# A change to a kernel

A Trainium2 kernel in raw Bass. Each change is traced through the code before it is run; then its result is given, and at the end why.

## The inputs

From the reference program:

~~~python
kernel_name = 'mk_xattn_ffn_d4_seqx_r8_c1eb67'
~~~

The reference program's inputs, by name, type and shape:

~~~text
x: float32 [4, 256, 256]
ctx_2048: float32 [4, 1601, 256]
pos_BxS2: int32 [4, 1601]
itok_BxS_4096_4607: int32 [4, 256]
L0_xattn_W_qkv: float32 [768, 256]
L0_xattn_W_o: float32 [256, 256]
L0_xattn_beta_q: float32 []
L0_xattn_beta_k: float32 []
L0_xattn_gate: float32 []
L0_xattn_log_tau: float32 []
L0_ffn_W1: float32 [8, 256, 512]
L0_ffn_b1: float32 [8, 512]
L0_ffn_W2: float32 [8, 512, 512]
L0_ffn_b2: float32 [8, 512]
L0_ffn_W3: float32 [8, 512, 256]
L0_ffn_b3: float32 [8, 256]
L0_ffn_Wg: float32 [256, 8]
L0_ffn_bg: float32 [8]
L1_xattn_Wq: float32 [2048, 256]
L1_xattn_Wk: float32 [512, 256]
L1_xattn_Wv: float32 [512, 256]
L1_xattn_Wo: float32 [256, 2048]
L1_xattn_q_norm_w: float32 [128]
L1_xattn_k_norm_w: float32 [128]
L1_ffn_weight: float32 [256, 256]
L1_ffn_scale_weight: float32 [256]
L1_ffn_bias: float32 [256]
L2_xattn_q_w: float32 [256, 256]
L2_xattn_q_b: float32 [256]
L2_xattn_k_w: float32 [256, 256]
L2_xattn_k_b: float32 [256]
L2_xattn_v_w: float32 [256, 256]
L2_xattn_v_b: float32 [256]
L2_xattn_k_img_w: float32 [256, 256]
L2_xattn_k_img_b: float32 [256]
L2_xattn_v_img_w: float32 [256, 256]
L2_xattn_v_img_b: float32 [256]
L2_xattn_o_w: float32 [256, 256]
L2_xattn_o_b: float32 [256]
L2_xattn_norm_q_w: float32 [256]
L2_xattn_norm_k_w: float32 [256]
L2_xattn_norm_k_img_w: float32 [256]
L2_ffn_Wg: float32 [256, 8]
L2_ffn_W1: float32 [8, 256, 352]
L2_ffn_W3: float32 [8, 256, 352]
L2_ffn_W2: float32 [8, 352, 256]
L2_ffn_sw1: float32 [256, 352]
L2_ffn_sw3: float32 [256, 352]
L2_ffn_sw2: float32 [352, 256]
L3_xattn_Wq: float32 [256, 2048]
L3_xattn_Wk: float32 [256, 512]
L3_xattn_Wv: float32 [256, 512]
L3_xattn_Wo: float32 [2048, 256]
L3_xattn_q_norm_w: float32 [128]
L3_xattn_k_norm_w: float32 [128]
L3_ffn_w_gate: float32 [256, 8]
L3_ffn_w_gate_up: float32 [8, 256, 256]
L3_ffn_w_down: float32 [8, 128, 256]
L3_ffn_w_sh_gate_up: float32 [256, 1024]
L3_ffn_w_sh_down: float32 [512, 256]
~~~

## The kernel

This version passes the check below. Parts that the changes do not touch are left out, as marked.

~~~python
from contextlib import ExitStack
import concourse.bass as bass
import numpy as np
from concourse import mybir
from concourse.alu_op_type import AluOpType as ALU
F32 = mybir.dt.float32
F32R = mybir.dt.float32r
I32 = mybir.dt.int32
U32 = mybir.dt.uint32
ACT = mybir.ActivationFunctionType
AX = mybir.AxisListType
P = 128
B, S, D = 4, 256, 256
CTX = 1601
CTXP = CTX + 1
DC = D // P
QT = S // P
TT = B * QT
CTILES = -(-CTX // P)
CLAST = CTX - (CTILES - 1) * P
TOPK_CTX = 54
# ... lines 22 to 24 left out
class Step:
    def __init__(self, eng, sem):
        self.eng, self.sem, self.n = eng, sem, 0
    def __call__(self, ins):
        self.n += 1
        ins.then_inc(self.sem, 1)
        self.eng.wait_ge(self.sem, self.n)
class Stage:
# ... lines 33 to 39 left out
    def sb(self, name, shape, dt=F32):
        return self.ctx.enter_context(self.nc.sbuf_tensor(f"{self.name}_{name}", shape, dt))
    def sem(self, name):
        s = self.ctx.enter_context(self.nc.semaphore(f"{self.name}_{name}"))
        self.sems.append(s)
        return s
# ... lines 46 to 52 left out
def make_constants(nc, m, load_first, load_weights):
    with Stage(nc, "const") as st:
        made = st.sem("made")
# ... lines 56 to 76 left out
def norm_block(nc, st, m, x_sb, zt_hi, zt_lo, tiles, x_src, sems, scratch, extra_loads=(), name="norm"):
# ... lines 78 to 82 left out
    with nc.Block(name=name) as block:
# ... lines 84 to 92 left out
        def _(dve):
            step = Step(dve, dstep)
# ... lines 95 to 135 left out
def memory_attention(nc, m, w):
    CH = [(a, min(a + 512, CTXP)) for a in range(0, CTXP, 512)]
    ROUNDS = -(-TOPK_CTX // 8)
    AT = (TOPK_CTX - 1) % 8
    TURN = [(c, t0, min(t0 + 4, CTILES)) for t0 in range(0, CTILES, 4) for c in range(DC)]
    NT = len(TURN)
    PT = [(t0, min(t0 + 4, CTILES)) for t0 in range(0, CTILES, 4)]
    FULL = (CTILES - 1) * P
    ITEMS = ([("CX", 0), ("CX", 1), ("NX", 0), ("CX", 2), ("CX", 3)] + [("Q", o) for o in range(DC)]
# ... lines 145 to 150 stand in the diff
        stats, mv, rstd, z = (st.sb("stats", [P, QT, 6]), st.sb("mv", [P, QT, 2]), st.sb("rstd", [P, 2, QT]),
                              st.sb("z", [P, QT, D]))
        rows = [st.sb(f"rows{i}", [P, CTILES, D]) for i in range(3)]
        wf = st.sb("wf", [P, 2, DC * D])
        wr = [st.sb(f"wr{i}", [P, 2, DC * D], F32R) for i in range(2)]
        minus_r = st.sb("minus_r", [P, P], F32R)
        knob = st.sb("knob", [P, 12])
        qt = [st.sb(f"qt{i}", [P, DC, S], F32R) for i in range(2)]
# ... lines 159 to 165 stand in the diff
        ot = [st.sb(f"ot{i}", [P, DC, S], F32R) for i in range(2)]
        wq_in, wo_in, knobs_in, x_in, xs_in, ct_out = [st.sem(n) for n in "wq_in wo_in knobs_in x_in xs_in ct_out".split()]
        rows_in = [st.sem(f"rows_in{i}") for i in range(B)]
# ... lines 169 to 176 stand in the diff
        coef = knob[:, 11:12]
        def number(b, task):
            return b * NI + ITEMS.index(task)
        def ring(i):
            return 4 if i < NI else 2
        def bank(i):
            return m.ps[:, 4 + i % ring(i), :]
        def parts(task):
            kind, k = task
            if kind == "CX":
                c, t0, t1 = TURN[k]
                a, e = t0 * P, min(t1 * P, CTX)
# ... lines 189 to 192 left out
        def load_first(sp):
# ... lines 194 to 198 left out
            sp.dma_start(rows[0][0:CLAST, CTILES - 1, :], w["ctx"][0, FULL:CTX, :]).then_inc(rows_in[0], 16)
# ... lines 200 to 206 left out
        with nc.Block(name="a0_all") as block:
            @block.sync
            def _(sp):
                def load_rows(b):
# ... lines 211 to 214 left out
                    sp.dma_start(rows[b % 3][0:CLAST, CTILES - 1, :], w["ctx"][b, FULL:CTX, :])\
                      .then_inc(rows_in[b], 16)
                def store(b):
                    sp.wait_ge(item_free, number(b, ("CX", NT - 1)) + 1)
# ... lines 219 to 229 left out
                sp.wait_ge(ct_out, 32 * B)
            @block.tensor
            def _(pe):
                def turn(b, task):
                    kind, k = task
                    i = number(b, task)
                    if i >= ring(i):
                        pe.wait_ge(item_free, i - ring(i) + 1)
# ... lines 238 to 258 left out
                    else:
                        pe.wait_ge(w_lo, 1)
                        pe.wait_ge(item_free, number(b, ("NX", 0)) + 1)
# ... lines 262 to 267 left out
                    ins.then_inc(item_ready, 1)
                def rest(b, task):
                    i = number(b, task)
                    (hi, _lo), width = parts(task)
                    if i == NI:
# ... lines 273 to 276 left out
                    pe.wait_ge(item_hi, i + 1)
                    pe.matmul(bank(i)[:, 0:width], minus_r[:, :], hi, start=False, stop=True, skip_group_check=True)\
                      .then_inc(item_rest, 1)
                def items(b):
                    for j, task in enumerate(ITEMS):
                        if b >= 2 and j == LATE:
                            project(b - 2, 1)
                        turn(b, task)
                        if b and j:
                            rest(b, ITEMS[j - 1])
                    if b:
                        rest(b, ITEMS[-1])
                def scores(b, q):
                    if QT * b + q:
                        pe.wait_ge(raw_ok, QT * b + q)
                    elif b == 0:
                        pe.wait_ge(zeroed, 2)
                    for k, (a, e) in enumerate(CH):
                        n = 0
                        if q == 0:
                            pe.wait_ge(item_free, max(number(b, ("Q", DC - 1)), number(b, ("CX", DC * (k + 1) - 1))) + 1)
                        for c in range(DC):
                            for s, v in HALVES:
                                ins = pe.matmul(m.ps[:, k, 0:e - a], qt[s][:, c, q * P:(q + 1) * P],
                                                ct[v][:, c, a:e], start=(n == 0), stop=(n == 3 * DC - 1))
                                n += 1
# ... lines 303 to 309 stand in the diff
                        elif j:
                            pe.wait_ge((o_lo, y_done)[k], j)
                        for t in range(t0, t1):
                            r = P if t < CTILES - 1 else CLAST
                            ins = pe.transpose(m.ps[0:r, 6 + k % 2, (t - t0) * P:(t - t0 + 1) * P],
                                               expd[:, q, t * P:t * P + r], m.ident[:, :])
# ... lines 316 to 334 left out
                items(0)
                scores(0, 0)
                scores(0, 1)
                for b in range(B):
                    if b + 1 < B:
                        items(b + 1)
# ... lines 341 to 344 left out
                    if b + 1 < B:
                        scores(b + 1, 0)
                    project(b, 0)
                    if b + 1 < B:
# ... lines 349 to 351 left out
                project(B - 1, 1)
            @block.scalar
            def _(act):
                def high(b, task):
                    i = number(b, task)
                    (hi, _lo), width = parts(task)
                    act.wait_ge(item_ready, i + 1)
                    if task == ("CX", 0) and b:
                        act.wait_ge(ct_out, 32 * b)
                    act.activation(hi, bank(i)[:, 0:width], ACT.Copy).then_inc(item_hi, 1)
                def low(b, task):
                    i = number(b, task)
# ... lines 364 to 371 stand in the diff
                    if b:
                        low(b, ITEMS[-1])
                def keep(b, q):
# ... lines 375 to 388 stand in the diff
                        r = P if t1 < CTILES else CLAST
                        act.wait_ge(pt_turned, j * len(PT) + k + 1)
                        act.activation(pt[0:r, t0:t1, q * P:(q + 1) * P],
                                       m.ps[0:r, 6 + k % 2, 0:(t1 - t0) * P]
# ... lines 393 to 399 left out
                act.activation(knob[:, 4:5], knob[:, GATE:GATE + 1], ACT.Exp, scale=-1.0).then_inc(kact, 1)
                act.activation(knob[:, 5:6], knob[:, TAU:TAU + 1], ACT.Exp).then_inc(kact, 1)
                act.wait_ge(wq_in, 16)
                act.wait_ge(coef_ok, 1)
                act.activation(wf[:, 0, :], wf[:, 0, :], ACT.Copy, scale=coef).then_inc(w_scaled, 1)
                act.wait_ge(w_scaled, 1)
                act.activation(wr[0][:, 0, :], wf[:, 0, :], ACT.Copy).then_inc(w_hi, 1)
                items(0)
# ... lines 408 to 420 stand in the diff
                    if b + 1 < B:
                        keep(b + 1, 0)
                        keep(b + 1, 1)
                    take_weights(b, 1)
                    take_output(b, 1)
            @block.gpsimd
# ... lines 427 to 436 stand in the diff
                def row_stats(b):
                    for q in range(QT):
                        ins = dve.bn_stats(stats[:, q, :], m.x[:, QT * b + q, :])
                    step(ins)
# ... lines 441 to 444 left out
                def normalise(b):
                    dve.wait_ge(rstd_ok, b + 1)
                    if b:
                        dve.wait_ge(item_ready, number(b - 1, ("NX", 0)) + 1)
                    for q in range(QT):
# ... lines 450 to 472 stand in the diff
                                      m.ps[:, 6, 0:D].rearrange("p (c n) -> p c n", c=DC),
                                      ot[0][:, :, q * P:(q + 1) * P].bitcast(F32), ALU.subtract)\
# ... lines 475 to 480 stand in the diff
                def first_low(task):
                    i = number(0, task)
                    (hi, lo), width = parts(task)
                    dve.wait_ge(item_hi, i + 1)
                    dve.tensor_tensor(lo, bank(i)[:, 0:width], hi.bitcast(F32), ALU.subtract).then_inc(item_free, 1)
# ... lines 486 to 493 left out
                step(dve.reciprocal(knob[:, 7:8], knob[:, 6:7]))
# ... lines 495 to 506 left out
                for b in range(B):
                    for r in range(ROUNDS):
                        largest(b, 0, r)
                        if r == 0 and b + 1 < B:
# ... lines 511 to 527 stand in the diff
KVH, REP = 4, 4
VW = HD + 1
GROUP_TURNS = {
    True: (
        "PR0 N0 R0 PX0", "Q0 R1 Q1", "RA0", "R2 QN0 KV0 KV1", "NZ0 R3 KV2 OX0 QR0", "OX1 QR1 KV3 QN1 QR2",
# ... lines 533 to 554 left out
GROUPS = B * KVH
# ... lines 556 to 582 left out
def grouped_attention(nc, m, name, w, rope):
    tiles = [(t * P, P if t < CTILES - 1 else CLAST, None) for t in range(CTILES)]
    if rope:
        tiles += [(CTX + q * P, P, q) for q in range(QT)]
    KT = len(tiles)
    NK = CTX + (S if rope else 0)
# ... lines 589 to 592 left out
    JG = NJ // NG
# ... lines 594 to 599 left out
    with Stage(nc, name) as st:
# ... lines 601 to 626 left out
        rsum = st.sb("rsum", [P, JG])
# ... lines 628 to 639 left out
        norm_in, zeroed = st.sem("norm_in"), st.sem("zeroed")
        ct_in = [st.sem(f"ct_in{i}") for i in range(2)]
        pos_in, rows_ok, angles, tab_ok = [st.sem(n) for n in "pos_in rows_ok angles tab_ok".split()]
        (x_in, pre0, pre1, pre2, stored, w_hi, w_lo, dstep, pstep, var_ok, nrstd_ok, z_ok,
         item_ready, item_act, item_free, k_scaled, q_scaled, k_ready, q_normed, r_ready, neg_done, diag_done,
         st_ready, exp_done, seeded, pv_done, o_done, x_done, x_copied) = [st.sem(n) for n in (
             "x_in pre0 pre1 pre2 stored w_hi w_lo dstep pstep var_ok nrstd_ok z_ok "
             "item_ready item_act item_free k_scaled q_scaled k_ready q_normed r_ready neg_done diag_done "
             "st_ready exp_done seeded pv_done o_done x_done x_copied").split()]
        pre = (pre0, pre1, pre2)
        def run(label, turns, attend):
            flat = [task for turn in turns for task in turn]
            items = [t for t in flat if t[0] in ("PX", "NX", "KV", "Q", "KX", "QX", "OX", "Y", "NB")]
            number = {task: i for i, task in enumerate(items)}
            acted = {task: i + 1 for i, task in enumerate(t for t in items if t[0] not in ("PX", "Y", "NB"))}
# ... lines 655 to 681 left out
            with nc.Block(name=label) as block:
                @block.sync
                def _(sp):
                    def load_positions(b):
# ... lines 686 to 688 left out
                        sp.dma_start(pos_i[CTILES - 1:CTILES, 0:CLAST],
                                     w["pos"][b:b + 1, full:CTX]).then_inc(pos_in, 16)
# ... lines 691 to 732 left out
                    def XC(g, _i):
                        b = g // KVH + 1
                        if b < B:
# ... lines 736 to 739 left out
                    def KV(g, t):
                        if g % KVH == KVH - 2 and t == CTILES - 1 and g + KVH < GROUPS:
                            sp.wait_ge(item_ready, number[("KV", g, t)] + 1)
                            load_context(g // KVH + 1, 0)
                            load_context(g // KVH + 1, 1)
                    def PR(g, _i):
                        b = g // KVH + 2
                        if b < B:
# ... lines 748 to 758 left out
                    sp.wait_ge(stored, 16 * (B - 1))
                @block.tensor
                def _(pe):
                    def begin(task):
                        i = number[task]
                        if i >= len(ITEM_BANKS):
                            pe.wait_ge(item_free, i - len(ITEM_BANKS) + 1)
                        return m.ps[:, bank(task), :]
                    def PX(g, _i):
                        out = begin(("PX", g, 0))
                        pe.wait_ge(rows_ok, turn_of_batch(g))
                        pe.transpose(out[:, 0:KT], pos_rows[:, :], m.ident[0:KT, 0:KT]).then_inc(item_ready, 1)
                    def NX(g, i):
# ... lines 772 to 777 left out
                        ins.then_inc(item_ready, 1)
                    def KV(g, t):
# ... lines 780 to 794 left out
                        ins.then_inc(item_ready, 1)
                    def Q(g, q):
# ... lines 797 to 799 left out
                        if g in norms and q == 0:
                            pe.wait_ge(item_free, number[norms[g]] + 1)
# ... lines 802 to 808 left out
                        ins.then_inc(item_ready, 1)
                    def KX(g, k):
# ... lines 811 to 817 left out
                        ins.then_inc(item_ready, 1)
                    def QX(g, k):
# ... lines 820 to 825 left out
                        ins.then_inc(item_ready, 1)
                    def OX(g, k):
# ... lines 828 to 831 left out
                        ins.then_inc(item_ready, 1)
                    def Y(g, q):
# ... lines 834 to 836 left out
                        pe.wait_ge(item_free, number[("OX", g, 1)] + 1)
# ... lines 838 to 845 left out
                        ins.then_inc(item_ready, 1)
                    def R(g, r):
# ... lines 848 to 851 left out
                        if r == 8:
                            pe.wait_ge(item_free, number[("KX", g, len(KB) - 1)] + 1)
# ... lines 854 to 859 left out
                    def NB(g, G):
                        out = begin(("NB", g, G))
                        pe.wait_ge(diag_done, diags[("R", g, 7 if G else 15)])
                        pe.matmul(out, m.ones_r[:, :],
                                  diag[:, G * JG:(G + 1) * JG, :].rearrange("p j n -> p (j n)"),
                                  start=True, stop=True).then_inc(item_ready, 1)
# ... lines 866 to 909 left out
                def _(act):
                    def W(g, k):
                        if loaded(g, k):
                            act.wait_ge(pre[k], 16 * loaded(g, k))
                        if k == 2 and ("Y", g, 1) in number:
                            act.wait_ge(item_ready, number[("Y", g, 1)] + 1)
                        act.activation(wr[k][0][:, :], wf[k][:, :], ACT.Copy).then_inc(w_hi, 1)
                    def begin(task):
                        act.wait_ge(item_ready, number[task] + 1)
# ... lines 919 to 921 left out
                    def KV(g, t):
# ... lines 923 to 927 left out
                        act.activation(square[0:r, i % 4, :], src[0:r, 0:HD], ACT.Square,
                                       accum_out=k_sq[0:r, 0, t:t + 1])
                        act.activation(v_rows[(g + 1) % 2][0:r, t, 0:HD], src[0:r, HD:2 * HD], ACT.Copy)\
                           .then_inc(item_act, 1)
                    def Q(g, q):
# ... lines 933 to 937 left out
                        for h in range(REP):
                            i = q * REP + h
                            ins = act.activation(square[:, 4 + h, :], src[:, h * HD:(h + 1) * HD],
                                                 ACT.Square, accum_out=q_sq[:, 0, i:i + 1])
# ... lines 942 to 952 left out
                    def exp(n):
                        r = tiles[n % KT][1]
                        act.wait_ge(st_ready, n + 1)
                        if n >= 3:
                            act.wait_ge(pv_done, n - 2)
                        act.activation(probs[0:r, n % 3, :], m.ps[0:r, 4 + n % 2, :], ACT.Exp)\
                           .then_inc(exp_done, 1)
                    def seed(n):
                        G, t = divmod(n % T, KT)
                        r = tiles[t][1]
                        if t == 0:
                            act.wait_ge(item_free, number[("NB", n // T if G else n // T - 1, G)] + 1)
# ... lines 965 to 973 left out
                    for n, turn in enumerate(turns):
                        if attend:
                            exp(n)
# ... lines 977 to 982 left out
                def _(pool):
                    step = Step(pool, pstep)
# ... lines 985 to 988 left out
                    def KN(g, c):
# ... lines 990 to 994 left out
                        pool.wait_ge(item_free, number[("KV", g, t1 - 1)] + 1)
# ... lines 996 to 998 left out
                    def QN(g, q):
                        if q == 0:
# ... lines 1001 to 1005 left out
                            pool.wait_ge(item_free, number[("Q", g, QT - 1)] + 1)
# ... lines 1007 to 1009 left out
                    def R(g, r):
# ... lines 1011 to 1014 left out
                        if r in (1, 9) and ("NB", g - 1, 1 if r == 1 else 0) in number:
                            pool.wait_ge(item_ready, number[("NB", g - 1, 1 if r == 1 else 0)] + 1)
# ... lines 1017 to 1040 left out
                def _(dve):
                    step = Step(dve, dstep)
# ... lines 1043 to 1046 left out
                    def begin(task):
                        if task in acted:
                            dve.wait_ge(item_act, acted[task])
                        else:
                            dve.wait_ge(item_ready, number[task] + 1)
                        return m.ps[:, bank(task), :]
                    def low(task, dst, hi, width):
                        src = begin(task)
                        dve.tensor_tensor(dst, src[:, 0:width], hi.bitcast(F32), ALU.subtract)\
                           .then_inc(item_free, 1)
# ... lines 1057 to 1074 left out
                    def KV(g, t):
                        r = tiles[t][1]
                        src = begin(("KV", g, t))
                        dve.tensor_tensor(k_rows[0:r, t, :], src[0:r, 0:HD], kw[0:r, :], ALU.mult)\
                           .then_inc(item_free, 1)
                    def Q(g, q):
                        src = begin(("Q", g, q))
                        dve.tensor_tensor(q_rows[:, q, :, :], src.rearrange("p (h n) -> p h n", h=REP),
                                          qw[:, :].unsqueeze(1).to_broadcast([P, REP, HD]), ALU.mult)\
                           .then_inc(item_free, 1)
# ... lines 1085 to 1128 left out
                    def Y(g, q):
                        src = begin(("Y", g, q))
                        dve.tensor_tensor(x_b[:, q, :], x_b[:, q, :], src[:, 0:D], ALU.add).then_inc(item_free, 1)
                        if g % KVH == 0:
                            dve.wait_ge(item_free, number[("Y", g, q)] + 1)
# ... lines 1134 to 1155 left out
                    def NB(g, G):
# ... lines 1157 to 1159 left out
                        dve.tensor_copy(negb[:, G, :], begin(("NB", g, G))).then_inc(item_free, 1)
                    def outputs(k):
# ... lines 1162 to 1164 left out
                        step(dve.reciprocal(rsum[:, :].unsqueeze(2), o[:, :, HD:VW]))
                        if G == 0 and g:
                            dve.wait_ge(item_free, number[("OX", g, 1)] + 1)
                        dve.tensor_tensor(o_rows[:, G * JG:(G + 1) * JG, :], o[:, :, 0:HD],
                                          rsum[:, :].unsqueeze(2).to_broadcast([P, JG, HD]), ALU.mult)\
# ... lines 1170 to 1178 left out
                    def PX(g, _i):
                        src = begin(("PX", g, 0))
                        step(dve.tensor_copy(pos_f[:, :], src[:, 0:KT]))
                        dve.engine_nop().then_inc(item_free, 1)
# ... lines 1183 to 1224 left out
        with nc.Block(name=f"{name}_last") as block:
            @block.sync
            def _(sp):
                sp.wait_ge(x_done, QT)
                sp.dma_start(m.x[:, (B - 1) * QT:B * QT, :], x_b[:, :, :]).then_inc(stored, 16)
                sp.wait_ge(stored, 16)
            @block.tensor
            def _(pe):
                for k in range(2):
                    for i in range(4):
                        ins = pe.transpose(m.ps[:, 2 + k, i * P:(i + 1) * P], o_rows[:, 4 * k + i, :], m.ident[:, :])
                    ins.then_inc(item_ready, 1)
                pe.wait_ge(item_free, 2)
                for q in range(QT):
# ... lines 1239 to 1246 left out
                    ins.then_inc(item_ready, 1)
            @block.scalar
            def _(act):
                for k in range(2):
                    act.wait_ge(item_ready, k + 1)
                    act.activation(ot[0][:, k * 512:(k + 1) * 512], m.ps[:, 2 + k, :], ACT.Copy).then_inc(item_act, 1)
            @block.vector
            def _(dve):
                for k in range(2):
                    dve.wait_ge(item_act, k + 1)
                    dve.tensor_tensor(ot[1][:, k * 512:(k + 1) * 512], m.ps[:, 2 + k, :],
                                      ot[0][:, k * 512:(k + 1) * 512].bitcast(F32), ALU.subtract).then_inc(item_free, 1)
                for q in range(QT):
                    dve.wait_ge(item_ready, 2 + q + 1)
# ... lines 1261 to 1263 left out
TOK = B * S
# ... lines 1265 to 1269 left out
class FfnBase:
    def __init__(self, st, m):
# ... lines 1272 to 1275 left out
        self.nsem = [st.sem("n_" + n) for n in NORM_SEMS]
    def norm(self, nc, st, m, extra=()):
# ... lines 1278 to 1280 left out
class Gates:
    def __init__(self, st):
        self.wg_f = st.sb("wg_f", [P, DC, NE])
        self.wg = [st.sb(f"wg{i}", [P, DC, NE], F32R) for i in range(2)]
        self.bias = st.sb("gate_bias", [P, NE])
# ... lines 1286 to 1294 left out
def gelu_experts(nc, m, w):
    H = 512
    HC = H // P
    NB, BS = SLOT_BLOCKS, SLOT_BLOCK
# ... lines 1299 to 1306 left out
    with Stage(nc, "f0") as st:
# ... lines 1308 to 1327 left out
        after = st.sb("after", [P, NB, NE])
# ... lines 1329 to 1336 left out
        made, dstep, gate_in, var_ok, rstd_ok, z_ok, z_turned, zt_ok, z_hi, z_lo = [
            st.sem(n) for n in "made dstep gate_in var_ok rstd_ok z_ok z_turned zt_ok z_hi z_lo".split()]
        logits, shifted, exped, hot_ok, const_ok, upto_ok, counted, ranked, of_ok, slot_ok, hot_slots_ok = [
            st.sem(n) for n in ("logits shifted exped hot_ok const_ok upto_ok counted ranked of_ok slot_ok "
                                "hot_slots_ok").split()]
        w_in, sent = m.w_in, m.sent
        z_in = [st.sem(f"z_in{i}") for i in range(2)]
        y_out = [st.sem(f"y_out{i}") for i in range(2)]
        w_hi, w_hi2, w_lo, t_ready, zt_hi, zt_lo, h_ready, hi_done, lo_done, full_done, y_ready, y_done = [
            st.sem(n) for n in ("w_hi w_hi2 w_lo t_ready zt_hi zt_lo h_ready hi_done lo_done full_done y_ready "
                                "y_done").split()]
# ... lines 1348 to 1351 left out
        with nc.Block(name="f0_all") as block:
            @block.gpsimd
            def _(pool):
                def fetch_weights(b):
                    if b >= 3:
                        pool.wait_ge(w_lo, split_no(b - 3, 3))
                        pool.wait_ge(hi_done, U * (b - 2))
                        pool.wait_ge(y_done, BQ * (b - 2))
# ... lines 1360 to 1382 left out
                pool.affine_select(out=upper[:, :], in_=upper[:, :], compare_op=ALU.is_ge, fill=-1.0, base=0,
# ... lines 1384 to 1400 left out
            def _(sp):
# ... lines 1402 to 1407 left out
                sp.dma_start(gates.bias[:, :], w["bg"].partition_broadcast(P)).then_inc(gate_in, 16)
# ... lines 1409 to 1411 left out
                for b in range(NB):
                    if b and b + 2 < NB:
                        load_rows(b + 2)
                    sp.wait_ge(y_done, BQ * (b + 1))
# ... lines 1416 to 1420 left out
            def _(pe):
# ... lines 1422 to 1472 left out
                def third(b):
                    pe.wait_ge(w_lo, split_no(b, 3))
                    for q in range(BQ):
                        if b:
                            pe.wait_ge(y_done, BQ * (b - 1) + q + 1)
# ... lines 1478 to 1518 left out
            def _(act):
                def split(b, part):
                    act.wait_ge(w_in[b % 3], 16 * (b // 3 + 1))
                    if b and part == 0:
                        act.wait_ge(h_ready, U * (b - 1) + HC)
                    elif b and part < 3:
                        act.wait_ge(h_ready, U * b)
                    elif b:
                        act.wait_ge(y_ready, BQ * b)
                    act.activation(wr[0][:, cuts[part]:cuts[part + 1]], wf[:, b % 3, cuts[part]:cuts[part + 1]], ACT.Copy)\
                       .then_inc(w_hi2 if part == 2 else w_hi, 1)
# ... lines 1530 to 1532 left out
                def unit(b, l, o):
# ... lines 1534 to 1537 left out
                    bias = wf[:, b % 3, B12 + HC * l + o:B12 + HC * l + o + 1]
                    act.activation(full[:, u % 3, :], m.ps[:, u % 4, 0:BS], ACT.Gelu, bias=bias).then_inc(full_done, 1)
                    act.activation(h[l][0][:, o, :], m.ps[:, u % 4, 0:BS], ACT.Gelu, bias=bias).then_inc(hi_done, 1)
# ... lines 1541 to 1546 left out
                act.activation(gates.prob[:, :, :], gates.logit[:, :, :], ACT.Exp).then_inc(exped, 1)
# ... lines 1548 to 1571 left out
            def _(dve):
                step = Step(dve, dstep)
# ... lines 1574 to 1588 left out
                def split(b, part):
                    if part == 2:
                        dve.wait_ge(w_hi2, b + 1)
                    else:
                        dve.wait_ge(w_hi, 3 * b + min(part, 2) + 1)
                    cols = slice(cuts[part], cuts[part + 1])
                    dve.tensor_tensor(wr[1][:, cols], wf[:, b % 3, cols], wr[0][:, cols].bitcast(F32), ALU.subtract)\
                       .then_inc(w_lo, 1)
# ... lines 1597 to 1606 left out
                def output(b, q):
# ... lines 1608 to 1610 left out
                    dve.tensor_tensor(yb[:, b % 2, q, :], m.ps[:, 4 + q, 0:D], wf[:, b % 3, B3:B3 + D], ALU.add)\
                       .then_inc(y_done, 1)
# ... lines 1613 to 1631 left out
                step(dve.tensor_tensor(gates.logit[:, :, :], m.ps[:, 4, 0:TT * NE].rearrange("p (t e) -> p t e", e=NE),
                                       gates.bias[:, :].unsqueeze(1).to_broadcast([P, TT, NE]), ALU.add))
# ... lines 1634 to 1638 left out
                step(dve.reciprocal(gates.row[:, 1, :], gates.row[:, 0, :]))
# ... lines 1640 to 1643 left out
                for t in range(TT):
                    ins = dve.max_index(out=gates.index[:, t, :], in_max=gates.top[:, t, :],
                                        in_values=gates.prob[:, t, :])
# ... lines 1647 to 1669 left out
                step(dve.tensor_tensor(after[:, :, :], block_f[:, :].unsqueeze(2).to_broadcast([P, NB, NE]),
                                       by_expert(ends, NB), ALU.is_ge))
# ... lines 1672 to 1717 left out
def scaled_linear(nc, m, w):
    with Stage(nc, "f1") as st:
# ... lines 1720 to 1723 left out
        bias = st.sb("bias", [P, D])
        w_full, w_hi, w_lo, y_ready, y_done, dstep = [
            st.sem(n) for n in ("w_full", "w_hi", "w_lo", "y_ready", "y_done", "dstep")]
        f.norm(nc, st, m, [(flat2(wf[:, :, :]), w["w"]), (scale[:, :], w["scale"].partition_broadcast(P)),
                           (bias[:, :], w["bias"].partition_broadcast(P))])
        with nc.Block(name="f1_linear") as block:
            @block.vector
            def _(dve):
# ... lines 1732 to 1736 left out
                step = Step(dve, dstep)
                step(dve.tensor_tensor(f.x[:, :, :], f.x[:, :, :],
                                       bias[:, :].unsqueeze(1).to_broadcast([P, TT, D]), ALU.add))
                for t in range(TT):
                    dve.wait_ge(y_ready, t + 1)
                    dve.tensor_tensor(f.x[:, t, :], f.x[:, t, :], m.ps[:, t, 0:D], ALU.add).then_inc(y_done, 1)
# ... lines 1743 to 1758 left out
def silu_experts(nc, m, w, out):
# ... lines 1760 to 1763 left out
    with Stage(nc, "f3") as st:
# ... lines 1765 to 1774 left out
        arrived = [st.sem(f"w_in{i}") for i in range(3)]
        wg_in, dstep, var_ok, rstd_ok, z_ok, turned, zt_hi, zt_lo, wg_split, iota_ok = [
            st.sem(n) for n in "wg_in dstep var_ok rstd_ok z_ok turned zt_hi zt_lo wg_split iota_ok".split()]
        logits, taken, shifted, exped, w_hi, w_lo, gu_ready, silu_done, full_done, h_hi, h_lo, y_ready, y_done, moved = [
            st.sem(n) for n in ("logits taken shifted exped w_hi w_lo gu_ready silu_done full_done h_hi h_lo y_ready "
# ... lines 1780 to 1788 left out
        with nc.Block(name="f3_all") as block:
            @block.sync
            def _(sp):
# ... lines 1792 to 1800 left out
                for t in range(0, TT, 2):
                    sp.wait_ge(y_done, TT * NE + t + 2)
# ... lines 1803 to 1805 left out
            def _(pe):
# ... lines 1807 to 1839 left out
                def down(u, hf):
# ... lines 1841 to 1843 left out
                    for t in range(hf * HT, (hf + 1) * HT):
                        if u >= SHARED:
                            pe.wait_ge(y_done, outputs_before(u, t))
# ... lines 1847 to 1865 left out
            def _(act):
# ... lines 1867 to 1870 left out
                def split(u):
                    act.wait_ge(arrived[u % 3], 16 * (u // 3 + 1))
                    if u >= 3:
                        act.wait_ge(gu_ready, 2 * u - 1)
                    act.activation(wr[0][:, u % 3, :], wf[:, u % 3, :], ACT.Copy).then_inc(w_hi, 1)
# ... lines 1876 to 1891 left out
                for i in range(2 * N):
# ... lines 1893 to 1897 left out
                    if i == 1:
                        act.wait_ge(shifted, 1)
                        act.activation(gates.prob[:, :, :], gates.logit[:, :, :], ACT.Exp).then_inc(exped, 1)
# ... lines 1901 to 1903 left out
                def split(u):
                    pool.wait_ge(w_hi, u + 1)
                    pool.tensor_tensor(wr[1][:, u % 3, :], wf[:, u % 3, :], wr[0][:, u % 3, :].bitcast(F32),
                                       ALU.subtract).then_inc(w_lo, 1)
# ... lines 1908 to 1924 left out
            def _(dve):
# ... lines 1926 to 1986 left out
                def outputs(u, hf):
                    for t in range(hf * HT, (hf + 1) * HT):
                        dve.wait_ge(y_ready, TT * (u - SHARED + 1) + (t | 1) + 1)
                        if u >= SHARED:
                            dve.wait_ge(y_done, TT * (u - SHARED) + t + 1)
# ... lines 1992 to 1996 left out
                        ins.then_inc(y_done, 1)
# ... lines 1998 to 2019 left out
def capacity_experts(nc, m, w):
# ... lines 2021 to 2023 left out
    HC = len(SIZES)
# ... lines 2025 to 2028 left out
    with Stage(nc, "f2") as st:
# ... lines 2030 to 2055 left out
        arrived = [st.sem(f"w_in{i}") for i in range(N)]
        expert_in = [st.sem(f"expert_in{i}") for i in range(EPB)]
        wg_in, dstep, var_ok, rstd_ok, z_ok, turned, zt_hi, zt_lo, wg_split, made, const_ok = [
            st.sem(n) for n in "wg_in dstep var_ok rstd_ok z_ok turned zt_hi zt_lo wg_split made const_ok".split()]
        logits, taken, shifted, exped, w_hi, w_lo, gu_ready, silu_done, full_done, h_hi, h_lo, y_ready, y_done = [
            st.sem(n) for n in ("logits taken shifted exped w_hi w_lo gu_ready silu_done full_done h_hi h_lo y_ready "
                                "y_done").split()]
        zr_hi, zr_lo, first_ok, ranked, flat_ok, fb_ready, fb_ok, hot_ok, sent, xd_ok = [
            st.sem(n) for n in "zr_hi zr_lo first_ok ranked flat_ok fb_ready fb_ok hot_ok sent xd_ok".split()]
        e_gate, e_up, e_silu, hid_ok, oe_ready, oe_hi, oe_lo, dt_ok, dt_used, c_ready, c_done = [
            st.sem(n) for n in "e_gate e_up e_silu hid_ok oe_ready oe_hi oe_lo dt_ok dt_used c_ready c_done".split()]
# ... lines 2067 to 2072 left out
        with nc.Block(name="f2_all") as block:
# ... lines 2074 to 2090 left out
            def _(pe):
# ... lines 2092 to 2124 left out
                def down(u, hf):
                    r = SIZES[u]
                    pe.wait_ge(h_lo, 2 * u + hf + 1)
                    for t in range(hf * HT, (hf + 1) * HT):
                        if u * TT + t >= 2:
                            pe.wait_ge(y_done, u * TT + t - 1)
# ... lines 2131 to 2182 left out
                def send_back(e):
                    if e == 0:
                        pe.wait_ge(fb_ok, 1)
                        pe.wait_ge(y_done, N * TT)
# ... lines 2187 to 2233 left out
                def split(u):
                    act.wait_ge(arrived[u], 16)
                    act.activation(wr[0][:, u, :], wf[:, u, :], ACT.Copy).then_inc(w_hi, 1)
# ... lines 2237 to 2287 left out
                def split(u):
                    pool.wait_ge(w_hi, u + 1)
                    pool.tensor_tensor(wr[1][:, u, :], wf[:, u, :], wr[0][:, u, :].bitcast(F32), ALU.subtract)\
                        .then_inc(w_lo, 1)
# ... lines 2292 to 2527 left out
def image_text_attention(nc, m, w):
# ... lines 2529 to 2536 left out
    KT = len(tiles)
# ... lines 2538 to 2558 left out
    with Stage(nc, "a2") as st:
# ... lines 2560 to 2585 left out
        small_in, ct_in, zeroed, w_hi, w_lo, dstep, pstep = [
# ... lines 2587 to 2597 left out
        ox_ready, o_taken, rows_ok, or_ready, or_hi, or_lo, y_ready, y_done, xb_done = [
# ... lines 2599 to 2622 left out
        with nc.Block(name="a2_all") as block:
# ... lines 2624 to 2791 left out
            def _(act):
# ... lines 2793 to 2798 left out
                def SQ(b, t):
# ... lines 2800 to 2808 left out
                    act.activation(square[0:r, n % 2, :], k_rows[0:r, t, :], ACT.Square,
                                   accum_out=sq[0:r, 0, t:t + 1]).then_inc(sq_done, 1)
                def QQ(b, q):
# ... lines 2812 to 2817 left out
                    act.activation(square[:, 2 + q, :], q_rows[:, q, :], ACT.Square,
                                   accum_out=sq[:, 0, KT + q:KT + q + 1]).then_inc(qq_done, 1)
# ... lines 2820 to 2885 left out
            def _(pool):
# ... lines 2887 to 2891 left out
                def inverse(a, e):
                    step(pool.tensor_scalar(sq[:, 1, a:e], sq[:, 0, a:e], 1.0 / D, 1e-6, ALU.mult, ALU.add))
                    return pool.tensor_tensor(sq[:, 2, a:e], sq[:, 1, a:e], m.nhalf[:, 0:1].to_broadcast([P, e - a]),
                                              ALU.pow)
# ... lines 2896 to 3183 left out
~~~

## The check

Each version is built for the chip and then run in the instruction-level simulator with its race detector on. The run must end, and the outputs must be finite and agree with the reference within bounds. A version can fail by a data race, a semaphore race, a deadlock, NaN or inf, wrong values, a read of memory that it has not written, or a refusal by the build. The simulator fills memory that was never written with NaN and refuses most reads of bytes that still belong to an earlier tile.

## Change 1, to the kernel above

~~~diff
--- before.py
+++ after.py
@@ -145,6 +145,7 @@
              + [("CX", k) for k in range(4, NT)])
     NI = len(ITEMS)
     LATE = 5
+    EXP_AT = NI - 3
     with Stage(nc, "a0") as st:
         zt = [st.sb(f"zt{i}", [P, DC, S], F32R) for i in range(2)]
         ct = [st.sb(f"ct{i}", [P, DC, CTXP], F32R) for i in range(2)]
@@ -159,7 +160,8 @@
         negm = st.sb("negm", [P, QT])
         raw = [st.sb(f"raw{i}", [P, QT, CTX]) for i in range(2)]
         work = st.sb("work", [P, CTX])
-        best = st.sb("best", [P, 8])
+        best = st.sb("best", [P, 2, 8])
+        kept = st.sb("kept", [P, CTX])
         expd = st.sb("expd", [P, QT, CTX])
         rsum = st.sb("rsum", [P, 2, QT])
         pt = st.sb("pt", [P, CTILES, S])
@@ -169,8 +171,9 @@
         first_rows = [st.sem(f"first_rows{i}") for i in range(len(PT) - 1)]
         w_scaled, w_hi, w_lo, kact, dstep, zeroed, coef_ok, var_ok, rstd_ok, z_ok = [
             st.sem(n) for n in "w_scaled w_hi w_lo kact dstep zeroed coef_ok var_ok rstd_ok z_ok".split()]
-        item_ready, item_hi, item_rest, item_free, s_ready, raw_ok, neg_ok, exp_ok, mask_ok = [
-            st.sem(n) for n in "item_ready item_hi item_rest item_free s_ready raw_ok neg_ok exp_ok mask_ok".split()]
+        item_ready, item_hi, item_rest, item_free, s_ready, raw_ok, neg_ok, exp_ok, top_ok = [
+            st.sem(n) for n in "item_ready item_hi item_rest item_free s_ready raw_ok neg_ok exp_ok top_ok".split()]
+        pstep, kept_ok, inv_ok = [st.sem(n) for n in "pstep kept_ok inv_ok".split()]
         minus_ok, pt_turned, pt_ok, o_ready, o_hi, o_lo, y_ready, y_done = [
             st.sem(n) for n in "minus_ok pt_turned pt_ok o_ready o_hi o_lo y_ready y_done".split()]
         GATE, TAU, BQ, BK = range(4)
@@ -303,7 +306,7 @@
                     ins.then_inc(s_ready, 1)
                 def turn_weights(b, q):
                     j = QT * b + q
-                    pe.wait_ge(mask_ok, j + 1)
+                    pe.wait_ge(exp_ok, j + 1)
                     for k, (t0, t1) in enumerate(PT):
                         if k >= 2:
                             pe.wait_ge(pt_ok, j * len(PT) + k - 1)
@@ -364,8 +367,10 @@
                     (_hi, lo), width = parts(task)
                     act.wait_ge(item_rest, i - NI + 1)
                     act.activation(lo, bank(i)[:, 0:width], ACT.Copy).then_inc(item_free, 1)
-                def items(b):
+                def items(b, exp_of=None):
                     for j, task in enumerate(ITEMS):
+                        if j == EXP_AT and b:
+                            exp(exp_of, 0)
                         high(b, task)
                         if b and j:
                             low(b, ITEMS[j - 1])
@@ -375,14 +380,17 @@
                     j = QT * b + q
                     act.wait_ge(s_ready, j + 1)
                     if b >= 2:
-                        act.wait_ge(mask_ok, j - 2 * QT + 1)
+                        act.wait_ge(kept_ok, j - 2 * QT + 1)
                     act.activation(raw[b % 2][:, q, :], flat2(m.ps[:, 0:4, :])[:, 0:CTX], ACT.Copy).then_inc(raw_ok, 1)
                 def exp(b, q):
                     j = QT * b + q
                     act.wait_ge(neg_ok, j + 1)
+                    act.wait_ge(kept_ok, j + 1)
                     if b:
                         act.wait_ge(pt_turned, (j - QT + 1) * len(PT))
-                    act.activation(expd[:, q, :], raw[b % 2][:, q, :], ACT.Exp, bias=negm[:, q:q + 1]).then_inc(exp_ok, 1)
+                        act.wait_ge(inv_ok, j - QT + 1)
+                    act.activation(expd[:, q, :], kept[:, :], ACT.Exp, bias=negm[:, q:q + 1],
+                                   accum_out=rsum[:, 0, q:q + 1]).then_inc(exp_ok, 1)
                 def take_weights(b, q):
                     j = QT * b + q
                     for k, (t0, t1) in enumerate(PT):
@@ -408,13 +416,12 @@
                 act.wait_ge(wo_in, 16)
                 act.activation(wr[0][:, 1, :], wf[:, 1, :], ACT.Copy).then_inc(w_hi, 1)
                 keep(0, 0)
-                exp(0, 0)
                 keep(0, 1)
                 for b in range(B):
-                    if b:
+                    if b + 1 < B:
+                        items(b + 1, b)
+                    else:
                         exp(b, 0)
-                    if b + 1 < B:
-                        items(b + 1)
                     take_weights(b, 0)
                     take_output(b, 0)
                     exp(b, 1)
@@ -427,10 +434,25 @@
             def _(pool):
                 for i in range(2):
                     pool.memset(ct[i][:, :, CTX:CTXP].bitcast(F32), 0.0).then_inc(zeroed, 1)
-                for b in range(B):
+                step = Step(pool, pstep)
+                def keep_largest(b, q):
+                    j = QT * b + q
+                    pool.wait_ge(top_ok, j + 1)
+                    if j:
+                        pool.wait_ge(exp_ok, j)
+                    step(pool.tensor_scalar(kept[:, :], raw[b % 2][:, q, :], best[:, j % 2, AT:AT + 1], -3.0e38,
+                                            ALU.is_lt, ALU.mult))
+                    pool.tensor_tensor(kept[:, :], kept[:, :], raw[b % 2][:, q, :], ALU.add).then_inc(kept_ok, 1)
+                def root(b):
                     pool.wait_ge(var_ok, b + 1)
                     pool.tensor_tensor(rstd[:, 1, :], rstd[:, 0, :], m.nhalf[:, 0:1].to_broadcast([P, QT]),
                                        ALU.pow).then_inc(rstd_ok, 1)
+                root(0)
+                for b in range(B):
+                    if b + 1 < B:
+                        root(b + 1)
+                    for q in range(QT):
+                        keep_largest(b, q)
             @block.vector
             def _(dve):
                 step = Step(dve, dstep)
@@ -450,23 +472,28 @@
                         dve.tensor_scalar(z[:, q, :], m.x[:, QT * b + q, :], mv[:, q, 0:1], rstd[:, 1, q:q + 1],
                                           ALU.subtract, ALU.mult).then_inc(z_ok, 1)
                 def largest(b, q, r):
+                    j = QT * b + q
                     left = raw[b % 2][:, q, :] if r == 0 else work[:, :]
+                    eight = best[:, j % 2, :]
                     if r == 0:
-                        dve.wait_ge(raw_ok, QT * b + q + 1)
-                    step(dve.max(out=best[:, :], in_=left))
+                        dve.wait_ge(raw_ok, j + 1)
+                        if j >= 2:
+                            dve.wait_ge(kept_ok, j - 1)
+                    if r == ROUNDS - 1:
+                        dve.max(out=eight, in_=left).then_inc(top_ok, 1)
+                        return
+                    step(dve.max(out=eight, in_=left))
                     if r == 0:
-                        if b or q:
-                            dve.wait_ge(exp_ok, QT * b + q)
-                        dve.tensor_scalar(negm[:, q:q + 1], best[:, 0:1], -1.0, None, ALU.mult).then_inc(neg_ok, 1)
-                    if r < ROUNDS - 1:
-                        step(dve.match_replace(out=work[:, :], in_to_replace=best[:, :], in_values=left,
-                                               imm_value=-3.0e38))
-                def mask(b, q):
-                    dve.wait_ge(exp_ok, QT * b + q + 1)
-                    step(dve.scalar_tensor_tensor(out=expd[:, q, :], in0=raw[b % 2][:, q, :],
-                                                  scalar=best[:, AT:AT + 1], in1=expd[:, q, :],
-                                                  op0=ALU.is_ge, op1=ALU.mult, accum_out=rsum[:, 0, q:q + 1]))
-                    dve.reciprocal(rsum[:, 1, q:q + 1], rsum[:, 0, q:q + 1]).then_inc(mask_ok, 1)
+                        if j >= 2:
+                            dve.wait_ge(exp_ok, j - 1)
+                        dve.tensor_scalar(negm[:, q:q + 1], eight[:, 0:1], -1.0, None, ALU.mult).then_inc(neg_ok, 1)
+                    step(dve.match_replace(out=work[:, :], in_to_replace=eight, in_values=left, imm_value=-3.0e38))
+                def inverse(b, q):
+                    j = QT * b + q
+                    dve.wait_ge(exp_ok, j + 1)
+                    if b:
+                        dve.wait_ge(y_done, j - QT + 1)
+                    dve.reciprocal(rsum[:, 1, q:q + 1], rsum[:, 0, q:q + 1]).then_inc(inv_ok, 1)
                 def output_low(b, q):
                     dve.wait_ge(o_hi, QT * b + q + 1)
                     dve.tensor_tensor(ot[1][:, :, q * P:(q + 1) * P],
@@ -475,6 +502,7 @@
                        .then_inc(o_lo, 1)
                 def add_output(b, q):
                     dve.wait_ge(y_ready, QT * b + q + 1)
+                    dve.wait_ge(inv_ok, QT * b + q + 1)
                     dve.scalar_tensor_tensor(out=m.x[:, QT * b + q, :], in0=m.ps[:, 7, 0:D],
                                              scalar=rsum[:, 1, q:q + 1], in1=m.x[:, QT * b + q, :], op0=ALU.mult,
                                              op1=ALU.add).then_inc(y_done, 1)
@@ -511,17 +539,18 @@
                             row_stats(b + 1)
                         if r == 1 and b + 1 < B:
                             normalise(b + 1)
-                        if r == 3 and b:
+                        if r == 4 and b:
+                            inverse(b - 1, 1)
                             output_low(b - 1, 1)
-                        if r == 4 and b:
+                        if r == 5 and b:
                             add_output(b - 1, 1)
-                    mask(b, 0)
                     for r in range(ROUNDS):
                         largest(b, 1, r)
-                        if r == 5:
-                            output_low(b, 0)
+                        if r == 3:
+                            inverse(b, 0)
+                    output_low(b, 0)
                     add_output(b, 0)
-                    mask(b, 1)
+                inverse(B - 1, 1)
                 output_low(B - 1, 1)
                 add_output(B - 1, 1)
 HD = 128
~~~

### Trace

1. The diff, hunk by hunk.
- `EXP_AT = NI - 3` is a new index.
- `best` becomes [P, 2, 8] and `kept` [P, CTX] is new.
- `mask_ok` goes; `top_ok`, `pstep`, `kept_ok`, `inv_ok` arrive.
- `turn_weights` waits on `exp_ok`.
- ACT `items` takes `exp_of` and issues `exp(b, 0)` inside itself.
- `keep` waits on `kept_ok`. `exp` reads `kept`, writes `rsum[:, 0, q]` by accumulator, and waits on `kept_ok` and `inv_ok`.
- The ACT main loop is reordered.
- Pool gains `keep_largest`, with `root` split out.
- DVE `largest` uses slot `j % 2`, `mask` becomes `inverse`, `add_output` waits on `inv_ok`, and the DVE loop moves `inverse`, `output_low` and `add_output`.

2. Constants. CTX 1601 gives CTILES 13, NT 8 and len(PT) 4. ITEMS is 5 + 2 + 4 = 11, so NI = 11, EXP_AT = 8, LATE = 5. ROUNDS = 7 and AT = 5. Seven rounds of eight, element 5 of the last, is the 54th largest, as TOPK_CTX asks.

3. Values. Is the mask the same set? Pool computes `(raw < best[AT]) * -3.0e38`, then adds raw. A kept element gets a zero product plus raw, which is exact. A masked one is about -3e38, finite even after the bias -max, and its exponential is 0. The old mask was `is_ge`, the complement, so ties agree. The ACT accumulator sums the same 54 terms (plus ties), as the ScalarE page describes for an accumulator output. The values hold.

4. Operand legality. Pool's `keep_largest` touches only `kept`, `raw` and `best`, all SBUF. `best[:, j % 2, AT:AT + 1]` is [P, 1] fp32. Input and output both have 1601 fp32 elements. Both `max` outputs are [P, 8]. Nothing here is in PSUM. The in-place `tensor_tensor` on `kept` follows a `step`, so its RAW is waited on.

5. Could slot `best[j % 2]` be overwritten while Pool reads it? For j = 2, DVE waits `kept_ok >= 1`, so keep_largest(0) is done. For j = 7 it waits for 6, so item 5 is done. The last round's `max` increments `top_ok`, and Pool waits `top_ok >= j + 1`. Within a round, `negm` reads `eight` without a step, but the stepped `match_replace` follows it on the FIFO engine before the next `max` writes. Closed by `dve.wait_ge(kept_ok, j - 1)`.

6. `work`: the last `max` of item j reads it and no longer steps. The next writer is the `match_replace` of item j+1, behind that item's stepped `max`. VectorE is strict FIFO, so the wait on that later increment covers the earlier read. `row_stats` uses the same form, stepping only its last `bn_stats`.

7. `kept`, a single buffer. Writer j waits `exp_ok >= j`, so exp(j-1) has finished; reader j waits `kept_ok >= j + 1`. For j = 0 there is no prior reader. Every byte is written before exp reads it.

8. `raw[b % 2]`: keep(2,0), j = 4, waits `kept_ok >= 1`. That is Pool's read of item 0, which itself followed `top_ok`, after DVE's stepped reads of raw. keep(3,1), j = 7, waits for 4. Both readers are covered. Pool's own read of raw follows ACT's write through `raw_ok`, then DVE, then `top_ok`.

9. `negm`, `rsum` and `expd`.
- `negm[q]` for item j waits `exp_ok >= j - 1`, so exp(j-2) is done.
- `rsum[:, 0, q]` is rewritten by exp j after `inv_ok >= j - 1`, so reciprocal j-2 is done.
- `rsum[:, 1, q]` is rewritten after `y_done >= j - 1`, so add_output(j-2) is done.
- add_output reads it after `inv_ok >= j + 1`.
- `expd[q]` waits `pt_turned` for j-2, and DVE no longer touches it. PE's `exp_ok >= j + 1` is therefore the right completion.

10. `root`: does `rstd` get overwritten early? root(b+1) needs `var_ok >= b + 2`, raised in DVE's largest(b,0) phase, after normalise(b). No.

11. Deadlock, first trip (b = 0). ACT issues keep(0,0), keep(0,1), then items(1,0) up to j = 7, then exp(0,0), which needs `kept_ok >= 1`. That needs all rounds of largest(0,0). DVE round 1 calls normalise(1) and needs `rstd_ok >= 2`. Pool runs root(0), root(1) before keep_largest(0,0), so this opens. ACT's NX item (j = 2) needs only round 1 of DVE. exp(0,0) then runs. DVE's inverse(0,0) in round 3 of largest(0,1) waits for it, and nothing in exp(0,0) waits for that round.

12. Middle trip (b = 1). DVE round 1 needs root(2). Pool reaches it after keep_largest(0,1), which needs `exp_ok >= 1`, already raised. Round 4 does inverse(0,1), needing `exp_ok >= 2`. exp(0,1) precedes keep(1,0) on ACT, so it was issued earlier. Round 5 waits on y_ready 2, from project(0,1), which PE issues in items(2) before turn 5. Turn 4 with a ring of two needs the low of item 2, and ACT does not stop until j = 8. So project issues while ACT stands at exp(1,0) at the latest. The suspicion of a ring between EXP_AT and LATE closes because 5 < 8.

13. Later in the trip, exp(1,1) needs keep_largest(1,1), hence all of largest(1,1). That phase waits only on exp(1,0) (round 3) and older counts. output_low(1,0) and add_output(1,0) now come after the seventh round. PE's project(1,0) needs them, and ACT's exp(1,1) needs neither. turn_weights(1,1) waits `y_done >= 3`, which follows. keep(2,0) needs scores(2,0), which PE issues before project(1,0).

14. Last trip (b = 3). There is no items(4), and DVE's round 5 of largest(3,0) needs y_ready 6, from project(2,1). Where PE issues it is left out. However, turn_weights(3,0) waits `y_done >= 6` at k = 1, in a line that stands unchanged, so in the passing order project(2,1) must precede it on PE. exp(3,0) is needed only at turn_weights(3,0) or later. inverse(3,1) then waits `exp_ok >= 8`, and exp(3,1) needs inv_ok 6, given in round 4 of largest(3,0). No cycle.

15. Counting semaphores. `inv_ok` is raised by DVE alone, in order (0,0), (0,1), (1,0) and so on. `kept_ok` is Pool alone, `top_ok` DVE alone, `pstep` Pool alone. No wait can be met by a different increment.

16. PSUM. ACT's keep still raises `raw_ok` before PE reuses banks 0 to 3. Banks 6 and 7 keep their `o_lo` and `y_done` waits. exp shares nothing with PSUM.

17. Space. Growth is 6404 + 32 bytes per partition. The printed buffers of this stage come to roughly 157 KB (zt 4096, ct 25632, rows 39936, raw 25616, work and kept 12808, expd 12808, pt 13312, the rest about 23 KB), against about 208 KiB. The global tensors on `m` are left out, so the total cannot be formed, but the printed part leaves about 54 KB.

18. Weighing. No printed line yields a race, a cycle or a wrong value. The riskiest new access is Pool's rewrite of the single `kept` buffer, closed by `pool.wait_ge(exp_ok, j)`. The riskiest order is ACT's stop at j = 8, closed by project coming at LATE = 5. Remaining doubt lies in the unseen global space and PE lines. The forecast is a pass.

Verdict before the run: it passes the check (chance of passing: 86 in 100).

### Result

The version passed the check. It also gave the right result on a Trainium2 chip.

## Why change 1 passed

A near version deadlocked:

~~~text
DeadlockException: Deadlock detected!
simulate(): machine quiescent with 25 timeline(s) still parked — deadlock:
  core 0 I-1142: parked on SemWait { wait: SyncWait { sync_type: semaphore, id: 133, ant_name: Some("a0_item_ready"), wait_mode: sem_ge_imm, wait_value: Some(14), wait_reg: None }, receive_overhead_ns: 8 }
  core 0 I-115: parked on SemWait { wait: SyncWait { sync_type: semaphore, id: 136, ant_name: Some("a0_item_free"), wait_mode: sem_ge_imm, wait_value: Some(22), wait_reg: None }, receive_overhead_ns: 0 }
[cut]
~~~

From that version to this one:

~~~diff
--- before.py
+++ after.py
@@ -146,5 +146,5 @@
     NI = len(ITEMS)
     LATE = 5
-    EXP_AT = 6
+    EXP_AT = NI - 3
     with Stage(nc, "a0") as st:
         zt = [st.sb(f"zt{i}", [P, DC, S], F32R) for i in range(2)]
@@ -444,8 +444,12 @@
                                             ALU.is_lt, ALU.mult))
                     pool.tensor_tensor(kept[:, :], kept[:, :], raw[b % 2][:, q, :], ALU.add).then_inc(kept_ok, 1)
-                for b in range(B):
+                def root(b):
                     pool.wait_ge(var_ok, b + 1)
                     pool.tensor_tensor(rstd[:, 1, :], rstd[:, 0, :], m.nhalf[:, 0:1].to_broadcast([P, QT]),
                                        ALU.pow).then_inc(rstd_ok, 1)
+                root(0)
+                for b in range(B):
+                    if b + 1 < B:
+                        root(b + 1)
                     for q in range(QT):
                         keep_largest(b, q)
~~~

The easiest place to break is Pool's order around `root`. In `largest(0, 0, r)`, DVE calls `normalise(1)` at r == 1, and it waits `rstd_ok >= 2`, which only `root(1)` raises. `keep_largest(0, 0)` needs `top_ok >= 1`, which DVE raises only at r == 6. Here Pool issues `root(0)`, then `root(b + 1)` ahead of `keep_largest(b, q)`, so DVE is released.

The near version's loop did the power for b and then both `keep_largest(b, q)`. DVE waited for `rstd_ok` 2 and Pool for `top_ok` 1, each behind the other.

The printed part of the message does not name that pair, but it fits. `a0_item_ready` at 14 is `high(1, ("NX", 0))`, since 11 + 2 + 1 = 14; that item needs the z which `normalise(1)` never wrote. `a0_item_free` at 22 is likely the sync queue's `store(1)`, since `("CX", 7)` of b = 1 is number 21. PE's own wait on z is left out.

In the kernel before the change, Pool ran only its two memsets and then the power for each b, with no `keep_largest` ahead of it. The deciding rule comes from the code: a queue that stops at a wait issues nothing behind it, so the producer must stand before any wait that depends on its consumer.

The trace in hindsight. Step 11 decided it: `root(0)` and `root(1)` precede `keep_largest(0,0)`, so DVE's `rstd_ok >= 2` opens. Step 12 repeats this for `root(2)`.

Step 13 is false where it says of `output_low(1,0)` and `add_output(1,0)` that "PE's project(1,0) needs them". `add_output(1, 0)` waits `y_ready >= 3`, which `project(1, 0)` raises, so it comes after that projection. The conclusion of no cycle stands.

Step 14 took the place of `project(2,1)` from the unchanged wait, as the PE lines are left out. Steps 12 and 13 also rest on unprinted parts of `project`. Step 17 could not form the total. The pass settles those order and space doubts for this build, and the chip gave the right result.

To carry over. When a new task joins a queue that already serves another engine, check that each result the other engine needs to reach the new task's signal is issued before the new task's wait, also one batch ahead.
